# A change to a kernel

A Trainium2 kernel in raw Bass. Each change is traced through the code before it is run; then its result is given, and at the end why.

## The inputs

From the reference program:

~~~python
kernel_name = 'mk_adaln_ffn_d4_seqx_r8_746b77'
~~~

The reference program's inputs, by name, type and shape:

~~~text
x: float32 [64, 32, 512]
itok_B_8_3872: int32 [64]
itok_B_1_14: int32 [64]
itok_B_0_7: int32 [64]
itok_B_9_3973: int32 [64]
L0_cond_log_dt: float32 [32]
L0_cond_C: float32 [32, 64, 2]
L0_cond_log_A_real: float32 [32, 64]
L0_cond_A_imag: float32 [32, 64]
L0_cond_D: float32 [32]
L0_ffn_weight_fp8: float8_e4m3fn [512, 512]
L0_ffn_weight_scale: float32 [1]
L1_cond_weight: float32 [16, 512, 512]
L1_ffn_w1: float32 [1376, 512]
L1_ffn_w2: float32 [1376, 512]
L1_ffn_w3: float32 [512, 1376]
L2_cond_W: float32 [512, 512]
L2_cond_Wr: float32 [8, 512]
L2_cond_A: float32 [8, 16, 512]
L2_cond_B: float32 [8, 512, 16]
L2_ffn_Wq: float32 [64, 512]
L2_ffn_Wr: float32 [48, 64]
L2_ffn_aux_keys: float32 [128, 64]
L2_ffn_aux_values: float32 [128, 512]
L2_ffn_Wvd: float32 [32, 512]
L2_ffn_Wvu: float32 [512, 32]
L2_ffn_Wu1: float32 [128, 512]
L2_ffn_bu1: float32 [128]
L2_ffn_Wu2: float32 [1, 128]
L2_ffn_bu2: float32 [1]
L2_ffn_gate_w1: float32 []
L2_ffn_gate_bias: float32 []
L2_ffn_log_rel: float32 [128]
L3_cond_conv_w: float32 [1, 1, 5]
L3_ffn_W: float32 [512, 512]
L3_ffn_b: float32 [512]
L3_ffn_A: float32 [512, 32]
L3_ffn_Bmat: float32 [32, 512]
L3_ffn_LiMEs: float32 [8, 32]
~~~

## The kernel

This version passes the check below. Parts that the changes do not touch are left out, as marked.

~~~python
import numpy as np
import concourse.bass as bass
from concourse import mybir
from contextlib import ExitStack
f32 = mybir.dt.float32
f16 = mybir.dt.float16
bf16 = mybir.dt.bfloat16
i32 = mybir.dt.int32
u8 = mybir.dt.uint8
u16 = mybir.dt.uint16
ALU = mybir.AluOpType
ACT = mybir.ActivationFunctionType
AX = mybir.AxisListType
P = 128
NB, S, D = 64, 32, 512
TOK = NB * S
DC = D // P
TB = 4
TW = TOK // TB
NT = TW // P
TT = TOK // P
MODES = 64
LA, LC = 16, 32
PAD = P
KROW = PAD + D
GH = 2
HG = S // GH
ADAPT = 16
GB = 8
NGR = (NB + ADAPT * (GB - 1)) // GB
HID = 1376
HCH = [min(P, HID - P * c) for c in range((HID + P - 1) // P)]
NH = len(HCH)
E, R = 8, 16
BOT, RDIM, NSLOT, VB = 64, 48, 128, 32
RANK = 32
BLK = 64
HALF = 1408
SENT = 6
CMULT = 67
ANCH = TOK // 2
# ... lines 42 to 45 left out
BOUNDS = ((NF4[:-1] + NF4[1:]) * np.float32(0.5)).astype(np.float32)
STEPS = (NF4[1:] - NF4[:-1]).astype(np.float32)
STEEP = 2.0 ** 40
ROUND = float(1.5 * 2 ** 23)
# ... lines 50 to 52 left out
TWO_PI = 2 * np.pi
PI_A = float(np.float32(6.28125))
PI_B = float(np.float32(np.round((TWO_PI - 6.28125) * 2 ** 21) / 2 ** 21))
PI_C = float(np.float32(TWO_PI - 6.28125 - PI_B))
C_ID = 0
C_MUL = C_ID + P
C_PH = C_MUL + CMULT
C_IOTA = C_PH + CMULT
C_L = C_IOTA + P
C_LREV = C_L + DC
C_PCOL = C_LREV + DC
C_BND = C_PCOL + 1
C_COLS = C_BND + len(BOUNDS)
# ... lines 66 to 83 left out
def build(nc, A, out):
    ctx = ExitStack()
    with ctx:
        def sb(name, shape, dt=f32):
            return ctx.enter_context(nc.sbuf_tensor(name, shape, dt))
        ps = ctx.enter_context(nc.psum_tensor("ps", [P, 8, 512], f32))
        kpad = nc.dram_tensor("kpad", [S, KROW], f32, kind="Internal")
        X = sb("X", [P, DC, TOK])
# ... lines 92 to 94 left out
        Y = yf.rearrange("p (c n) -> p c n", c=DC)
        uf = Up[:, :, :].rearrange("p c n -> p (c n)")
        uc = uf[:, 0:DC * TOK].rearrange("p (c n) -> p c n", c=DC)
        T = sb("T", [P, 2, GH, D])
# ... lines 99 to 146 left out
        order = sb("order", [1, NB + ADAPT + 1 + NGR], i32)
        WS = w3f[:, 0:2 * DC * D].rearrange("p (s c o) -> p s c o", s=2, c=DC)
# ... lines 149 to 156 left out
        wvd = tail[:, 1920:2048].rearrange("p (c o) -> p c o", c=DC)
        avT = acc[:, 0:512].rearrange("p (c o) -> p c o", c=DC)
# ... lines 159 to 162 left out
        akT = sb("akT", [BOT + 1, NSLOT])
# ... lines 164 to 173 left out
        limT = sb("limT", [RANK, E])
# ... lines 175 to 180 left out
        def cut(n, parts=P):
            a = free[0]
            free[0] += n
            assert free[0] <= DC * TOK
            return uf[0:parts, a:a + n]
        def tiles(n, k, parts=P):
            return cut(n * k, parts).rearrange("p (t k) -> p t k", t=n)
# ... lines 188 to 196 left out
        v2, bm, aT = cut(D), cut(D, RANK), cut(D, RANK)
        PR = w1f[:, 0:TT * NSLOT].rearrange("p (t k) -> p t k", t=TT)
        PT = w1f[:, 2048:4096]
        w48 = w1f[:, 5120:5120 + DC * (RANK + 2 * E)].rearrange("p (c k) -> p c k", c=DC)
        w16 = w48[:, :, RANK:]
        ZW = RANK + 2 * E
# ... lines 203 to 212 left out
        wT = w3f[0:E, 2048:3072]
        l3w = w3f[:, 3584:5632].rearrange("p (c o) -> p c o", c=DC)
        var = sb("var", [P, TT, 2])
        lv = sb("lv", [P, TT])
        lvs = sb("lvs", [P, 2])
        lrn = sb("lrn", [P, TT])
        den = sb("den", [P, TT])
        gq = sb("gq", [P, 6, TT])
        s = {}
        for n in """g_u g_xs d_nrm m_ready m_used l_xt g_used g_nrm d_rmx g_dq g_step a_fo g_x2 l_cst l_s4 l_w0 l_u l_x l_len l_ids l_kpad l_strip0 l_strip1 l_raw0 l_raw1 l_wa0 l_wa1 l_late l_prep l_l3w
                l_sml l_diag l_out d_b p_b d_sl
                v_step a_step d_ones d_mask g_mask d_ang a_ang d_pp p_k d_k d_w0 p_conv d_conv p_ffn0 d_x1
                d_oneh p_ord d_ord p_ad ad_out  d_dq p_qt a_qt p_gu a_silu d_h p_down d_x2
                p_prep a_v1 p_v2 prep_done p_lg d_gl a_ge d_gate p_ha a_ha p_gx d_hg p_c2 a_c2 g_xc
                p_tr d_st p_q a_q p_rq a_rq p_gup a_gu p_lr a_lr p_sc d_am a_pr a_lv p_lv a_sg d_un a_gt
                d_pn p_pt a_pt p_aux d_x3 p_y d_ys a_yg d_gex p_gb d_c3 p_z a_z p_sl d_mx g_mx d_lg3 a_e3 d_th a_mk
                d_w3 p_wt a_wt p_pm d_zp p_o d_o""".split():
            s[n] = ctx.enter_context(nc.semaphore(n))
        block = ctx.enter_context(nc.Block())
        UNITS = [(1, c) for c in range(NH)] + [(3, q) for q in range(4)]
        NU = len(UNITS)
        PARTS = 3 * NU
        LV = (len(NF4) - 1) // 3
        assert LV * 3 == len(BOUNDS)
        BANKS0 = [4, 5, 0, 1, 2, 3]
        QB = np.cumsum([0] + [2 if k == 1 else (NH + 3) // 4 for k, _ in UNITS]).tolist()
        K_CONV = np.cumsum([2 if g in (7, 15) else 1 for g in range(HG)]).tolist()
        K_FFN0 = (K_CONV[-1] + np.cumsum([2, 1, 2, 1])).tolist()
        K_AD = [min(K_FFN0[-1] + a + 1, 39) for a in range(ADAPT)]
        K_UP = [max(39, min(39 + n, PARTS)) for n in range(NH)]
        assert K_UP[-1] == PARTS and K_AD[-1] == 39
        W3_FIRST = NH
        def shared(k):
            return k < K_FFN0[-1] or k >= K_AD[8]
        def split_cols(k):
            w = unit_shape(k // 3)[1]
            return w - w // 8 // 32 * 32 if shared(k) else w
        def pool_norm(u):
            return u > 0 and shared(3 * u - 2)
        def pool_scale(u):
            return shared(3 * u + 2)
        def normed(eng, u):
            if pool_norm(u):
                eng.wait_ge(s["g_nrm"], sum(pool_norm(i) for i in range(u + 1)))
            else:
                eng.wait_ge(s["d_nrm"], sum(not pool_norm(i) for i in range(u + 1)))
        def parts_of(K, i, first=0):
            return range(K[i - 1] if i else first, K[i])
        def units_between(a, b):
            return [u for u in range(NU) if a < 3 * u + 3 <= b]
        def turns_conv(g):
            if g == 0:
                return []
            return units_between(K_CONV[g - 2] if g >= 2 else 0, K_CONV[g - 1]) + (
                units_between(K_CONV[g - 1], K_CONV[g]) if g == HG - 1 else [])
        def turns_ffn0(tb):
            return units_between(K_FFN0[tb - 1] if tb else K_CONV[-1], K_FFN0[tb])
        def turns_ad(a):
            if a == 0:
                return []
            return [u for u in units_between(K_AD[a - 2] if a >= 2 else K_FFN0[-1], K_AD[a - 1]) if u < W3_FIRST]
        TURN_UP = {0: [W3_FIRST + 1], 5: [W3_FIRST + 2], 8: [W3_FIRST + 3]}
        def unit_shape(u):
            return (HCH[UNITS[u][1]], 2 * D) if UNITS[u][0] == 1 else (P, HALF)
        def acc_of(u):
            return acc if u % 2 == 0 else tf if u >= 7 else xtail
        def banks_before(u):
            return QB[u - 1] if u >= 2 else 0
# ... lines 281 to 301 left out
        def g_levels(m):
            return sum(shared(i // LV) for i in range(m + 1))
        def tok(tb):
            return slice(tb * TW, (tb + 1) * TW)
        def tile(tb, t):
            return slice(tb * TW + t * P, tb * TW + (t + 1) * P)
        @block.sync
        def _(sp):
# ... lines 310 to 348 left out
            sp.dma_start(kv[:, PAD:KROW].rearrange("h (a c) -> a h c", a=LA), ksb).then_inc(s["l_kpad"], 16)
            sp.wait_ge(s["l_kpad"], 32)
            for g in range(HG):
                if g >= 2:
# ... lines 353 to 356 left out
                if g == 1:
                    xT = A["xT"].rearrange("(c p) n -> p c n", p=P)
                    sp.dma_start(X[:, 0:DC - 1, :], xT[:, 0:DC - 1, :]).then_inc(s["l_x"], 16)
                    sp.dma_start(X[:, DC - 1, 0:TOK - HALF], xT[:, DC - 1, 0:TOK - HALF]).then_inc(s["l_x"], 16)
                    sp.wait_ge(s["d_w0"], 1)
                    load_unit(1)
# ... lines 363 to 366 left out
            sp.wait_ge(s["p_qt"], QB[6])
            sp.dma_start(xtail, xT[:, DC - 1, TOK - HALF:]).then_inc(s["l_xt"], 16)
            for u in units_between(K_CONV[-1], K_FFN0[-2]):
                load_unit(u + 2)
# ... lines 371 to 386 left out
            for u in units_between(K_AD[-3], K_AD[-1]):
                load_unit(u + 2)
            sp.wait_ge(s["m_ready"], 15 * NU)
            sp.wait_ge(s["g_used"], g_levels(15 * NU - 1))
            for dst, name in ((l2a, "l2a"), (l2u, "wu1"), (l2q, "wq"), (wvd, "wvd")):
                sp.dma_start(dst, A[name].rearrange("(c p) o -> p c o", p=P)).then_inc(s["l_late"], 16)
            sp.dma_start(l2b, A["l2b"]).then_inc(s["l_late"], 16)
            sp.wait_ge(s["p_qt"], QB[NU])
            sp.dma_start(l2w, A["l2w"].rearrange("(c p) o -> p c o", p=P)).then_inc(s["l_late"], 16)
            sp.dma_start(avT, A["avT"].rearrange("(c p) o -> p c o", p=P)).then_inc(s["l_prep"], 16)
            sp.dma_start(wvu, A["wvu"]).then_inc(s["l_prep"], 16)
            sp.wait_ge(s["p_down"], TB * NH)
            sp.wait_ge(s["d_x2"], NB // 8)
            sp.wait_ge(s["g_x2"], NB - NB // 8)
            sp.dma_start(bm, A["bmat"]).then_inc(s["l_prep"], 16)
            sp.dma_start(aT, A["l3aT"]).then_inc(s["l_prep"], 16)
            sp.dma_start(w48[:, :, 0:RANK], A["l3a"].rearrange("(c p) o -> p c o", p=P)).then_inc(s["l_l3w"], 16)
            sp.dma_start(l3w, A["l3w"].rearrange("(c p) o -> p c o", p=P)).then_inc(s["l_l3w"], 16)
            sp.dma_start(diag, A["diag"]).then_inc(s["l_diag"], 16)
            for n in range(TB * DC):
                tb, oc = n // DC, n % DC
                sp.wait_ge(s["d_o"], n + 1)
                sp.dma_start(out[oc * P:(oc + 1) * P, tok(tb)], X[:, oc, tok(tb)]).then_inc(s["l_out"], 16)
            sp.wait_ge(s["l_out"], 16 * TB * DC)
        @block.gpsimd
        def _(pool):
            pool.dma_start(idc_i[:, :], A["ids"].rearrange("(n a) -> n a", a=1)).then_inc(s["l_ids"], 16)
            pool.dma_start(idr_i[:, :], A["ids"].partition_broadcast(NB)).then_inc(s["l_ids"], 16)
            for dst, src in ((l2r[:, :, :], A["wr"].rearrange("(c p) o -> p c o", p=P)), (rq48[:, :], A["wrq"]),
                             (akT[0:BOT, :], A["akT"]),
# ... lines 417 to 425 left out
                             (lc_i[:, :], A["len3"].rearrange("(n a) -> n a", a=1))):
                pool.dma_start(dst, src).then_inc(s["l_sml"], 16)
            for q in range(4):
                src = A["lang"][q]
                pool.dma_start(lan_i[q * S:(q + 1) * S, :], src.partition_broadcast(S)).then_inc(s["l_sml"], 16)
            pool.wait_ge(s["d_mask"], 1)
            for c in range(DC):
                pool.wait_ge(s["l_u"], 16 * DC)
                v = uc[:, c, :].rearrange("p (h b) -> p h b", b=NB)
                nc.gpsimd.tensor_tensor(v, v, mrev[:, c:c + 1, :].to_broadcast([P, S, NB]), ALU.mult
                                        ).then_inc(s["g_u"], 1)
            count = [0]
            def link(ins):
                count[0] += 1
                ins.then_inc(s["g_step"], 1)
                pool.wait_ge(s["g_step"], count[0])
            def levels(k):
                u = k // 3
                h, w = unit_shape(u)
                w0_ = split_cols(k)
                if w0_ == w:
                    return
                ac = acc_of(u)[0:h, w0_:w]
                normed(pool, u)
                if k % 3 == 0 and banks_before(u):
                    pool.wait_ge(s["p_qt"], banks_before(u))
                elif k % 3 and not shared(k - 1):
                    pool.wait_ge(s["m_used"], LV * k)
                for i in range(LV * (k % 3), LV * (k % 3 + 1)):
                    dst = lstep[0:h, 0:w - w0_] if i else ac
                    link(nc.gpsimd.tensor_scalar(dst, raw[0:h, u % 2, w0_:w], float(BOUNDS[i]), float(STEPS[i]),
                                                 ALU.is_gt, ALU.mult))
                    if i:
                        last = nc.gpsimd.tensor_tensor(ac, ac, dst, ALU.add)
                    else:
                        last = nc.gpsimd.tensor_scalar(ac, ac, float(NF4[0]), None, ALU.add)
                    last.then_inc(s["g_used"], 1)
                    pool.wait_ge(s["g_used"], g_levels(15 * u + i))
                if k % 3 == 1 and u + 1 < NU:
                    v = u + 1
                    h, w = unit_shape(v)
                    pool.wait_ge(s["d_rmx"], v + 1)
                    r = raw[0:h, v % 2, 0:w].rearrange("p (n k) -> p n k", k=BLK)
                    nc.gpsimd.tensor_tensor(r, r, rmax[0:h, 0:w // BLK].unsqueeze(2).to_broadcast([h, w // BLK, BLK]),
                                            ALU.mult).then_inc(s["g_nrm"], 1)
                    pool.wait_ge(s["g_nrm"], sum(pool_norm(i) for i in range(v + 1)))
                if k % 3 == 2 and pool_scale(u):
                    pool.wait_ge(s["m_used"], 15 * (u + 1))
                    acb = acc_of(u)[0:h, 0:w].rearrange("p (n k) -> p n k", k=BLK)
                    nc.gpsimd.tensor_tensor(acb, acb, amax[0:h, u % 2, 0:w // BLK].unsqueeze(2).to_broadcast(
                        [h, w // BLK, BLK]), ALU.mult).then_inc(s["g_dq"], 1)
            for k in range(K_FFN0[-1]):
                levels(k)
            pool.wait_ge(s["d_ord"], 1)
            pool.wait_ge(s["d_x1"], TB * DC)
            with pool.Fori(0, NB) as t:
                b = pool.value_load(order[0:1, bass.ds(t, 1)], min_val=0, max_val=NB - 1)
                pool.tensor_copy(Y[:, :, bass.ds(t * S, S)], X[:, :, bass.ds(b * S, S)]).then_inc(s["g_xs"], 1)
            nc.gpsimd.memset(Yp[:, DC * TOK:], 0.0).then_inc(s["g_xs"], GB)
            for k in range(K_FFN0[-1], PARTS):
                levels(k)
            for tb in range(TB):
                pool.wait_ge(s["a_fo"], tb + 1)
                n_ = TW // S if tb < TB - 1 else TW // S // 2
                with pool.Fori(0, n_) as t:
                    b = pool.value_load(order[0:1, bass.ds(t + tb * (TW // S), 1)], min_val=0, max_val=NB - 1)
                    pool.tensor_tensor(X[:, :, bass.ds(b * S, S)], X[:, :, bass.ds(b * S, S)],
                                       Up[:, :, bass.ds(t * S + tb * TW, S)], ALU.add).then_inc(s["g_x2"], 1)
            for tb in range(TB):
                pool.wait_ge(s["a_c2"], tb + 1)
                pool.wait_ge(s["p_c2"], tb + 1)
                nc.gpsimd.tensor_tensor(X[:, :, tok(tb)], X[:, :, tok(tb)], Y[:, :, tok(tb)], ALU.add
                                        ).then_inc(s["g_xc"], 1)
            pool.wait_ge(s["d_mx"], 1)
            nc.gpsimd.partition_all_reduce(gm4, mx4, P, bass.bass_isa.ReduceOp.absmax).then_inc(s["g_mx"], 1)
        NSML = 16 * 20
        @block.scalar
        def _(act):
# ... lines 504 to 507 left out
            def levels(k):
                u = k // 3
                h, w = unit_shape(u)
                normed(act, u)
                for i in range(LV * (k % 3), LV * (k % 3 + 1)):
                    m = 15 * u + i
                    if m >= 2:
                        act.wait_ge(s["m_used"], m - 1)
                    nc.scalar.activation(above[0:h, m % 2, 0:split_cols(k)], raw[0:h, u % 2, 0:split_cols(k)], ACT.Relu,
                                         scale=STEEP, bias=cst[0:h, C_BND + i:C_BND + i + 1]).then_inc(s["m_ready"], 1)
            def evac_quant(u):
                for m, pairs in enumerate(quant_dests(u)):
                    act.wait_ge(s["p_qt"], QB[u] + m + 1)
                    for dst, src in pairs:
                        last = nc.scalar.activation(dst, src, ACT.Copy)
                    last.then_inc(s["a_qt"], 1)
            def step(k):
                levels(k)
                if k % 3 == 0 and k:
                    evac_quant(k // 3 - 1)
# ... lines 528 to 532 left out
            for a in range(ADAPT):
# ... lines 534 to 537 left out
                with act.If(lo < hi), act.Fori(lo, hi) as g:
                    t = act.value_load(order[0:1, bass.ds(g + (NB + ADAPT + 1), 1)], min_val=0, max_val=NB - 1)
                    act.wait_ge(s["p_ad"], g + 2)
                    act.activation(Up[:, :, bass.ds(t * S, GB * S)],
                                   gslot[:, bass.ds(g % 2, 1), :, :].rearrange("p a c n -> p (a c) n"),
                                   ACT.Copy).then_inc(s["ad_out"], 1)
                for u in turns_ad(a):
                    evac_quant(u)
            evac_quant(W3_FIRST)
            def layer1_out(tb):
                act.wait_ge(s["p_down"], (tb + 1) * NH)
                nc.scalar.activation(Up[:, :, tok(tb)], ps[:, 4:8, :], ACT.Copy).then_inc(s["a_fo"], 1)
            for n in range(TB * NH):
                h = HCH[n % NH]
# ... lines 552 to 558 left out
                    act.wait_ge(s["d_h"], n - 1)
                nc.scalar.activation(sg[n % 2][0:h, :], ps[0:h, n % 2, :], ACT.Silu).then_inc(s["a_silu"], 1)
                if n in TURN_UP:
                    evac_quant(TURN_UP[n][0])
            layer1_out(TB - 2)
            layer1_out(TB - 1)
            act.wait_ge(s["p_prep"], 1)
            nc.scalar.activation(v1, ps[0:VB, 1, 0:NSLOT], ACT.Copy).then_inc(s["a_v1"], 1)
            nc.scalar.activation(rk[0:RDIM, :], ps[0:RDIM, 0, 0:NSLOT], ACT.Copy,
                                 scale=float(RDIM ** -0.5)).then_inc(s["prep_done"], 1)
            nc.scalar.activation(w16[:, :, E:2 * E], ps[:, 2, 0:DC * E].rearrange("p (c e) -> p c e", c=DC),
                                 ACT.Copy).then_inc(s["prep_done"], 1)
            act.wait_ge(s["p_v2"], 1)
            nc.scalar.activation(v2, ps[:, 3, :], ACT.Copy).then_inc(s["prep_done"], 1)
            def gates(tb):
                act.wait_ge(s["p_ha"], tb + 1)
                if tb:
                    act.wait_ge(s["d_hg"], tb)
                nc.scalar.activation(ha, ps[:, 0, :], ACT.Copy).then_inc(s["a_ha"], 1)
                act.wait_ge(s["d_gl"], tb + 1)
                nc.scalar.activation(ge, ge, ACT.Exp).then_inc(s["a_ge"], 1)
            gates(0)
            for tb in range(TB):
                act.wait_ge(s["p_c2"], tb + 1)
                nc.scalar.activation(Y[:, :, tok(tb)], ps[:, 4:8, :], ACT.Copy).then_inc(s["a_c2"], 1)
                if tb + 1 < TB:
                    gates(tb + 1)
                act.wait_ge(s["p_q"], tb + 1)
                if tb:
                    act.wait_ge(s["p_sc"], tb)
                nc.scalar.activation(qT[0:BOT, :], ps[0:BOT, 0, :], ACT.Copy).then_inc(s["a_q"], 1)
                act.wait_ge(s["p_rq"], tb + 1)
                nc.scalar.activation(rqT[0:RDIM, :], ps[0:RDIM, 1, :], ACT.Copy).then_inc(s["a_rq"], 1)
                act.wait_ge(s["p_gup"], tb + 1)
                nc.scalar.activation(gu, ps[:, 4, :], ACT.Gelu_apprx_tanh, bias=bu1[:, 0:1]).then_inc(s["a_gu"], 1)
                act.wait_ge(s["p_lr"], tb + 1)
                nc.scalar.activation(lrn[:, tb * NT:(tb + 1) * NT], ps[:, 5, 0:NT], ACT.Copy).then_inc(s["a_lr"], 1)
                act.wait_ge(s["d_am"], tb + 1)
                for t in range(NT):
# ... lines 598 to 607 left out
            def gate3(tb):
                act.wait_ge(s["d_ys"], tb + 1)
                nc.scalar.activation(ysm[:, 2, 0:S], ysm[:, 1, 0:S], ACT.Sigmoid).then_inc(s["a_yg"], 1)
            for tb in range(TB):
                act.wait_ge(s["p_pt"], tb + 1)
                nc.scalar.activation(PT[:, tok(tb)], ps[:, tb % 2, :], ACT.Copy).then_inc(s["a_pt"], 1)
                if tb >= 2:
                    gate3(tb - 2)
            gate3(TB - 2)
            gate3(TB - 1)
            for tb in range(TB):
                act.wait_ge(s["p_z"], tb + 1)
                nc.scalar.activation(zt[:, tok(tb)], ps[0:RANK + 2 * E, 2, :], ACT.Copy).then_inc(s["a_z"], 1)
            act.wait_ge(s["d_lg3"], 1)
            nc.scalar.activation(pr3, lg3, ACT.Exp).then_inc(s["a_e3"], 1)
            act.wait_ge(s["d_th"], 1)
            nc.scalar.activation(mk3, mk3, ACT.Sigmoid, scale=2.0).then_inc(s["a_mk"], 1)
            for k in range(2):
                act.wait_ge(s["p_wt"], k + 1)
                nc.scalar.activation(wT[:, k * 512:(k + 1) * 512], ps[0:E, 2 + k, :], ACT.Copy).then_inc(s["a_wt"], 1)
        @block.tensor
        def _(pe):
            def mm(o, l, r, start, stop, **kw):
                return nc.tensor.matmul(o, l, r, start=start, stop=stop, **kw)
# ... lines 632 to 641 left out
            def turn_unit(u):
                kind, c = UNITS[u]
                if pool_scale(u):
                    pe.wait_ge(s["g_dq"], sum(pool_scale(i) for i in range(u + 1)))
                else:
                    pe.wait_ge(s["d_dq"], sum(not pool_scale(i) for i in range(u + 1)))
                n = QB[u]
                acc = acc_of(u)
                groups = []
                if kind == 1:
                    h = HCH[c]
                    for m in range(2):
                        groups.append([(ps[:, 6 + (n + m) % 2, k * P:k * P + h],
                                        acc[0:h, m * D + k * P:m * D + (k + 1) * P], h) for k in range(DC)])
                else:
                    o = (c % 2) * (HALF - HID)
                    for m, c0 in enumerate(range(0, NH, 4)):
                        groups.append([(ps[0:HCH[i], 6 + (n + m) % 2, (i - c0) * P:(i - c0 + 1) * P],
                                        acc[:, o + i * P:o + i * P + HCH[i]], P) for i in range(c0, min(c0 + 4, NH))])
                for m, group in enumerate(groups):
                    if n + m >= 2:
                        pe.wait_ge(s["a_qt"], n + m - 1)
                    else:
                        pe.wait_ge(s["d_k"], 1)
                    for dst, src, h in group:
                        last = nc.tensor.transpose(dst, src, ident[0:h, 0:h])
                    last.then_inc(s["p_qt"], 1)
            pe.wait_ge(s["g_u"], DC)
            for g in range(HG):
                pe.wait_ge(s[f"l_strip{g % 2}"], 16 * (g // 2 + 1))
# ... lines 672 to 686 left out
            for n in range(TB * DC):
                tb, oc = n // DC, n % DC
                if n >= len(BANKS0):
                    pe.wait_ge(s["d_x1"], n - len(BANKS0) + 1)
                for c in range(DC):
                    last = mm(ps[:, BANKS0[n % len(BANKS0)], :], w0[:, c, oc * P:(oc + 1) * P], Y[:, c, tok(tb)], c == 0, c == DC - 1)
                last.then_inc(s["p_ffn0"], 1)
                if oc == DC - 1:
                    for u in turns_ffn0(tb):
                        turn_unit(u)
            pe.wait_ge(s["ad_out"], 2)
            pe.sem_inc(s["p_ad"], 1)
            for a in range(ADAPT):
                pe.wait_ge(s[f"l_wa{a % 2}"], 16 * (a // 2 + 1))
                lo = pe.value_load(order[0:1, NB + a:NB + a + 1], min_val=0, max_val=NGR)
                hi = pe.value_load(order[0:1, NB + a + 1:NB + a + 2], min_val=0, max_val=NGR)
                with pe.If(lo < hi), pe.Fori(lo, hi) as g:
                    t = pe.value_load(order[0:1, bass.ds(g + (NB + ADAPT + 1), 1)], min_val=0, max_val=NB - 1)
                    pe.wait_ge(s["ad_out"], g + 1)
                    pe.wait_ge(s["g_xs"], t + GB)
                    for oc in range(DC):
                        for c in range(DC):
                            last = mm(gslot[:, bass.ds(g % 2, 1), oc, :].rearrange("p a n -> p (a n)"),
                                      WS[:, a % 2, c, oc * P:(oc + 1) * P],
                                      Yp[:, bass.ds(t * S + c * TOK, GB * S)], c == 0, c == DC - 1)
                    last.then_inc(s["p_ad"], 1)
                for u in turns_ad(a):
                    turn_unit(u)
            pe.wait_ge(s["ad_out"], hi + 2)
            def up(n):
                tb, c, h = n // NH, n % NH, HCH[n % NH]
                if n < NH:
                    pe.wait_ge(s["a_qt"], QB[n + 1])
                if n >= 2:
                    pe.wait_ge(s["d_h"], n - 1)
                for w, bk in ((W1T, n % 2), (W2T, 2 + n % 2)):
                    for k in range(DC):
                        last = mm(ps[0:h, bk, :], w[:, k, c * P:c * P + h], Up[:, k, tok(tb)], k == 0, k == DC - 1)
                last.then_inc(s["p_gu"], 1)
            def down(n):
                tb, c, h = n // NH, n % NH, HCH[n % NH]
                pe.wait_ge(s["d_h"], n + 1)
                if c == 0 and tb:
                    pe.wait_ge(s["a_fo"], tb)
                for oc in range(DC):
                    last = mm(ps[:, 4 + oc, :], W3T[0:h, c, oc * P:(oc + 1) * P], hs[0:h, c, :], c == 0, c == NH - 1)
                last.then_inc(s["p_down"], 1)
            turn_unit(W3_FIRST)
            for n in range(NH):
                up(n)
                for u in TURN_UP.get(n, []):
                    turn_unit(u)
            pe.wait_ge(s["a_qt"], QB[NU])
            for n in range(TB * NH):
                down(n)
                if n + NH < TB * NH:
                    up(n + NH)
            pe.wait_ge(s["l_sml"], NSML)
            pe.wait_ge(s["l_prep"], 64)
            pe.wait_ge(s["l_late"], 16 * 6)
            pe.wait_ge(s["a_silu"], TB * NH)
            pe.wait_ge(s["d_h"], TB * NH)
            mm(ps[0:RDIM, 0, 0:NSLOT], rq48[:, :], akT[0:BOT, :], True, True)
            for c in range(DC):
                mm(ps[0:VB, 1, 0:NSLOT], wvd[:, c, :], avT[:, c, :], c == 0, c == DC - 1)
            for c in range(DC):
                last = mm(ps[:, 2, c * E:(c + 1) * E], aT[:, c * P:(c + 1) * P], limT[:, :], True, True)
            last.then_inc(s["p_prep"], 1)
            pe.wait_ge(s["a_v1"], 1)
            mm(ps[:, 3, :], v1, wvu, True, True).then_inc(s["p_v2"], 1)
            pe.wait_ge(s["prep_done"], 4)
            pe.wait_ge(s["d_x2"], NB // 8)
            pe.wait_ge(s["g_x2"], NB - NB // 8)
            def gates(tb):
                if tb >= 2:
                    pe.wait_ge(s["a_rq"], tb - 1)
                    pe.wait_ge(s["a_q"], tb - 1)
                for t in range(NT):
                    for c in range(DC):
                        last = mm(ps[:, 1, t * E:(t + 1) * E], X[:, c, tile(tb, t)], l2r[:, c, :], c == 0, c == DC - 1)
                last.then_inc(s["p_lg"], 1)
                for c in range(DC):
                    last = mm(ps[:, 0, :], l2a[:, c, :], X[:, c, tok(tb)], c == 0, c == DC - 1)
                last.then_inc(s["p_ha"], 1)
            gates(0)
            for tb in range(TB):
                for oc in range(DC):
                    if tb:
                        if oc == 0:
                            pe.wait_ge(s["a_gu"], tb)
                        if oc == 1:
                            pe.wait_ge(s["a_lr"], tb)
                        if oc == 2:
                            pe.wait_ge(s["d_am"], tb)
                    for c in range(DC):
                        mm(ps[:, 4 + oc, :], l2w[:, c, oc * P:(oc + 1) * P], X[:, c, tok(tb)], c == 0, False)
                pe.wait_ge(s["d_gate"], tb + 1)
                if tb:
                    pe.wait_ge(s["d_st"], NT * tb)
                for t in range(NT):
                    last = nc.tensor.transpose(ps[:, 2, t * P:(t + 1) * P],
                                               gt[:, t, :], ident)
                last.then_inc(s["p_gx"], 1)
                pe.wait_ge(s["d_hg"], tb + 1)
                for oc in range(DC):
                    last = mm(ps[:, 4 + oc, :], l2b[:, oc * P:(oc + 1) * P], hgx, False, True)
                last.then_inc(s["p_c2"], 1)
                if tb + 1 < TB:
                    gates(tb + 1)
                pe.wait_ge(s["a_c2"], tb + 1)
                if tb + 1 < TB:
                    pe.wait_ge(s["a_ha"], tb + 2)
                for c in range(DC):
                    last = mm(ps[0:BOT, 0, :], l2q[:, c, :], Y[:, c, tok(tb)], c == 0, c == DC - 1)
                last.then_inc(s["p_q"], 1)
                for c in range(DC):
                    last = mm(ps[:, 4, :], l2u[:, c, :], Y[:, c, tok(tb)], c == 0, c == DC - 1)
                last.then_inc(s["p_gup"], 1)
                pe.wait_ge(s["a_q"], tb + 1)
                if tb + 1 < TB:
                    pe.wait_ge(s["d_gl"], tb + 2)
                mm(ps[0:RDIM, 1, :], rq48[:, :], qT[0:BOT, :], True, True).then_inc(s["p_rq"], 1)
                for t in range(NT):
                    if tb or t >= 2:
                        pe.wait_ge(s["d_st"], NT * tb + t - 1)
                    for c in range(DC):
                        last = nc.tensor.transpose(ps[:, 3 - t % 2, c * P:(c + 1) * P], Y[:, c, tile(tb, t)], ident)
                    last.then_inc(s["p_tr"], 1)
                pe.wait_ge(s["a_rq"], tb + 1)
                for t in range(NT):
                    mm(ps[:, 6, t * NSLOT:(t + 1) * NSLOT], rqT[:, t * P:(t + 1) * P], rk[:, :], True, True)
                    last = mm(ps[:, 7, t * NSLOT:(t + 1) * NSLOT], qT[:, t * P:(t + 1) * P], akT[:, :], True, True)
                last.then_inc(s["p_sc"], 1)
                pe.wait_ge(s["a_gu"], tb + 1)
                for t in range(NT):
                    last = mm(ps[:, 5, t:t + 1], gu[:, t * P:(t + 1) * P], wu2[:, :], True, True)
                last.then_inc(s["p_lr"], 1)
            pe.wait_ge(s["a_lv"], 1)
            mm(ps[:, 0, 0:1], ones[:, :], lvs[:, 0:1], True, True).then_inc(s["p_lv"], 1)
            pe.wait_ge(s["d_pn"], 1)
            def masked_sums(tb):
                pe.wait_ge(s["d_x3"], tb + 1)
                if tb >= 2:
                    pe.wait_ge(s["d_ys"], tb - 1)
                for c in range(DC):
                    last = mm(ps[0:NB, 2 + tb % 2, :], mnat[:, c, :], X[:, c, tok(tb)], c == 0, c == DC - 1)
                last.then_inc(s["p_y"], 1)
# ... lines 834 to 840 left out
                if tb:
                    pe.wait_ge(s["d_x3"], tb)
                for oc in range(DC):
                    last = mm(ps[:, 4 + oc, :], v2[:, oc * P:(oc + 1) * P], PT[:, tok(tb)], True, True)
                last.then_inc(s["p_aux"], 1)
                if tb:
                    masked_sums(tb - 1)
            masked_sums(TB - 1)
            pe.wait_ge(s["l_l3w"], 32)
            pe.wait_ge(s["prep_done"], 4)
            def spread_gate(tb):
                pe.wait_ge(s["d_gex"], tb + 1)
                if tb >= 2:
                    pe.wait_ge(s["d_c3"], tb - 1)
                mm(ps[:, tb % 2, :], ones[0:NB, :], gex[tb], True, True).then_inc(s["p_gb"], 1)
            spread_gate(0)
            for tb in range(TB):
                if tb + 1 < TB:
                    spread_gate(tb + 1)
# ... lines 860 to 888 left out
            for tb in range(TB):
# ... lines 890 to 894 left out
                for oc in range(DC):
                    if tb:
                        pe.wait_ge(s["d_o"], (tb - 1) * DC + oc + 1)
                    if oc == 0:
                        pe.wait_ge(s["d_zp"], tb + 1)
                    mm(ps[:, 4 + oc, :], bm[:, oc * P:(oc + 1) * P], zp[tb % 2], True, True).then_inc(s["p_o"], 1)
        @block.vector
        def _(dve):
            V = nc.vector
            count = [0]
            def link(ins):
                count[0] += 1
                ins.then_inc(s["v_step"], 1)
                dve.wait_ge(s["v_step"], count[0])
            def tt(o, a, b, op):
                link(V.tensor_tensor(o, a, b, op))
            def ts(o, a, x, y, op0, op1):
                link(V.tensor_scalar(o, a, x, y, op0, op1))
            def stt(o, a, x, b, op0, op1):
                link(V.scalar_tensor_tensor(out=o, in0=a, scalar=x, in1=b, op0=op0, op1=op1))
# ... lines 915 to 994 left out
            def cmul(xr, xi, ar, ai, br, bi):
                tt(t1, ar, br, ALU.mult)
                tt(t2, ai, bi, ALU.mult)
                tt(xr, t1, t2, ALU.subtract)
                tt(t1, ar, bi, ALU.mult)
                tt(t2, ai, br, ALU.mult)
                tt(xi, t1, t2, ALU.add)
# ... lines 1002 to 1060 left out
            def levels(k):
                u = k // 3
                h, w = unit_shape(u)
                ac = acc_of(u)[0:h, 0:split_cols(k)]
                if k % 3 and k and shared(k - 1) and not shared(k):
                    dve.wait_ge(s["g_used"], g_levels(LV * k - 1))
                if k % 3 == 0 and banks_before(u):
                    dve.wait_ge(s["p_qt"], banks_before(u))
                if k % 3 == 1 and u + 1 < NU:
                    start_unit(u + 1)
                for i in range(LV * (k % 3), LV * (k % 3 + 1)):
                    m = 15 * u + i
                    dve.wait_ge(s["m_ready"], m + 1)
                    src = above[0:h, m % 2, 0:split_cols(k)]
                    if i == 0:
                        V.tensor_scalar(ac, src, float(STEPS[0]), float(NF4[0]), ALU.min, ALU.add
                                        ).then_inc(s["m_used"], 1)
                    else:
                        V.scalar_tensor_tensor(out=ac, in0=src, scalar=float(STEPS[i]), in1=ac,
                                               op0=ALU.min, op1=ALU.add).then_inc(s["m_used"], 1)
                    dve.wait_ge(s["m_used"], m + 1)
                if k % 3 == 2 and not pool_scale(u):
                    nb = w // BLK
                    if g_levels(LV * k + LV - 1):
                        dve.wait_ge(s["g_used"], g_levels(LV * k + LV - 1))
                    acb = acc_of(u)[0:h, 0:w].rearrange("p (n k) -> p n k", k=BLK)
                    V.tensor_tensor(acb, acb, amax[0:h, u % 2, 0:nb].unsqueeze(2).to_broadcast([h, nb, BLK]), ALU.mult
                                    ).then_inc(s["d_dq"], 1)
                    dve.wait_ge(s["d_dq"], sum(not pool_scale(i) for i in range(u + 1)))
            def conv_out(g):
                dve.wait_ge(s["p_conv"], g + 1)
                V.tensor_tensor(Y.rearrange("p c (b s) -> p c s b", s=S)[:, :, g * GH:(g + 1) * GH, :],
                                ps[:, g % 4, :].rearrange("p (c k b) -> p c k b", c=DC, k=GH),
                                mnat[:, :, :].unsqueeze(2).to_broadcast([P, DC, GH, NB]), ALU.mult
                                ).then_inc(s["d_conv"], 1)
            start_unit(0)
            for g in range(HG):
                for k in parts_of(K_CONV, g):
                    levels(k)
                conv_out(g)
            dve.wait_ge(s["l_x"], 32)
            for n in range(TB * DC):
                tb, oc = n // DC, n % DC
                if oc == 0:
                    for k in parts_of(K_FFN0, tb, K_CONV[-1]):
                        levels(k)
                dve.wait_ge(s["p_ffn0"], n + 1)
                if tb:
                    dve.wait_ge(s["l_xt"], 16)
                V.scalar_tensor_tensor(out=X[:, oc, tok(tb)], in0=ps[:, BANKS0[n % len(BANKS0)], :], scalar=wsc[:, 0:1],
                                       in1=X[:, oc, tok(tb)], op0=ALU.mult, op1=ALU.add).then_inc(s["d_x1"], 1)
            dve.wait_ge(s["d_conv"], HG)
            for c in range(DC):
                link(V.tensor_scalar(mnat[:, c, :], lenf[:, 1, :], cst[:, C_L + c:C_L + c + 1], None, ALU.is_gt))
            for a in range(ADAPT):
                for k in parts_of(K_AD, a, K_FFN0[-1]):
                    levels(k)
            dve.wait_ge(s["l_sml"], NSML)
            link(V.tensor_copy(lan[:, :], lan_i[:, :]))
            tt(lbias[:, :, :], cst[:, C_IOTA:C_IOTA + E].unsqueeze(1).to_broadcast([P, TT, E]),
               lan[:, :].unsqueeze(2).to_broadcast([P, TT, E]), ALU.is_equal)
# ... lines 1122 to 1124 left out
            def hidden(n):
                h = HCH[n % NH]
                dve.wait_ge(s["a_silu"], n + 1)
                if n >= NH:
                    dve.wait_ge(s["p_down"], n - NH + 1)
                V.tensor_tensor(hs[0:h, n % NH, :], sg[n % 2][0:h, :], ps[0:h, 2 + n % 2, :], ALU.mult
                                ).then_inc(s["d_h"], 1)
# ... lines 1132 to 1135 left out
            for n in range(TB * NH):
                if n + NH < TB * NH:
                    hidden(n + NH)
            dve.wait_ge(s["a_fo"], TB)
            with dve.Fori(NB - NB // 8, NB) as t:
                b = dve.value_load(order[0:1, bass.ds(t, 1)], min_val=0, max_val=NB - 1)
                dve.tensor_tensor(X[:, :, bass.ds(b * S, S)], X[:, :, bass.ds(b * S, S)],
                                  Up[:, :, bass.ds(t * S, S)], ALU.add).then_inc(s["d_x2"], 1)
            dve.wait_ge(s["g_x2"], NB - NB // 8)
            dve.wait_ge(s["d_x2"], NB // 8)
            for i in range(SENT):
                link(V.memset(repl[:, :, 2 + i:3 + i], -1e30 * (i + 1)))
                link(V.memset(vals[:, :, E + i:E + i + 1], -1e30 * (i + 1)))
            link(V.memset(rqT[:, :], 1.0))
            link(V.memset(qT[BOT:BOT + 1, :], 1.0))
            dve.wait_ge(s["l_l3w"], 32)
            link(V.tensor_copy(w16[:, :, 0:E], l3w[:, :, 0:E]))
            dve.wait_ge(s["p_prep"], 1)
            V.tensor_scalar(akT[0:BOT, :], akT[0:BOT, :], float(BOT ** -0.5), None, ALU.mult).then_inc(s["prep_done"], 1)
            def gates(tb):
                dve.wait_ge(s["p_lg"], tb + 1)
                tt(vals[:, :, 0:E], ps[:, 1, 0:NT * E].rearrange("p (t e) -> p t e", e=E),
                   lbias[:, tb * NT:(tb + 1) * NT, :], ALU.add)
                for t in range(NT):
                    link(V.max(top[:, t, :], vals[:, t, 0:E]))
                link(V.tensor_copy(repl[:, :, 0:2], top[:, :, 0:2]))
                V.tensor_tensor(ge, vals[:, :, 0:E], top[:, :, 0:1].to_broadcast([P, NT, E]), ALU.subtract
                                ).then_inc(s["d_gl"], 1)
                for t in range(NT):
                    link(V.match_replace(vrep[:, t, 0:E + SENT], repl[:, t, :], vals[:, t, 0:E + SENT], -3e38))
                ts(gs, vrep[:, :, 0:E], -2e38, None, ALU.is_lt, ALU.bypass)
                dve.wait_ge(s["a_ge"], tb + 1)
                tt(gs, gs, ge, ALU.mult)
                link(V.tensor_reduce(z4[:, 0, :], gs, AX.X, ALU.add))
                link(V.reciprocal(z4[:, 1, :], z4[:, 0, :]))
                ts(z4[:, 2, :], z4[:, 1, :], 2.0, None, ALU.mult, ALU.bypass)
                tt(gs, gs, z4[:, 2, :].unsqueeze(2).to_broadcast([P, NT, E]), ALU.mult)
                V.tensor_copy(gt.rearrange("p t (e r) -> p t e r", e=E), gs.unsqueeze(3).to_broadcast([P, NT, E, R])
                              ).then_inc(s["d_gate"], 1)
            gates(0)
            for tb in range(TB):
                dve.wait_ge(s["a_ha"], tb + 1)
                dve.wait_ge(s["p_gx"], tb + 1)
                if tb:
                    dve.wait_ge(s["p_c2"], tb)
                V.tensor_tensor(hgx, ha, ps[:, 2, :], ALU.mult).then_inc(s["d_hg"], 1)
                if tb + 1 < TB:
                    gates(tb + 1)
                for t in range(NT):
                    dve.wait_ge(s["p_tr"], tb * NT + t + 1)
# ... lines 1186 to 1197 left out
                tt(am, am, ps[:, 7, :].rearrange("p (t k) -> p t k", t=NT), ALU.add)
                V.tensor_reduce(nmx, am, AX.X, ALU.max, negate=True).then_inc(s["d_am"], 1)
                dve.wait_ge(s["d_am"], tb + 1)
            V.tensor_copy(lvs[:, 1:2], ones[:, 0:1]).then_inc(s["d_st"], 1)
# ... lines 1202 to 1216 left out
            tt(gq[:, 4, :], gq[:, 4, :], gq[:, 3, :], ALU.mult)
            V.tensor_tensor(PR, PR, gq[:, 4, :].unsqueeze(2).to_broadcast([P, TT, NSLOT]), ALU.mult).then_inc(s["d_pn"], 1)
            dve.wait_ge(s["l_diag"], 16)
            link(V.memset(ysm[:, :, :], 0.0))
# ... lines 1221 to 1242 left out
            def gated(tb):
                dve.wait_ge(s["p_gb"], tb + 1)
                V.tensor_tensor(Y[:, :, tok(tb)], X[:, :, tok(tb)], ps[:, tb % 2, :].unsqueeze(1).to_broadcast([P, DC, TW]),
                                ALU.mult).then_inc(s["d_c3"], 1)
# ... lines 1247 to 1290 left out
            def ranks(tb):
                dve.wait_ge(s["p_pm"], tb + 1)
                if tb >= 2:
                    dve.wait_ge(s["p_o"], (tb - 1) * DC)
                V.scalar_tensor_tensor(out=zp[tb % 2], in0=ps[0:RANK, tb % 2, :], scalar=0.5, in1=zt[0:RANK, tok(tb)],
                                       op0=ALU.mult, op1=ALU.mult).then_inc(s["d_zp"], 1)
# ... lines 1297 to 1302 left out
def kernel(**inputs):
# ... lines 1304 to 1334 left out
    arrays, A = {}, {}
    for name, a in lay.items():
        a = _np.ascontiguousarray(a)
        arrays[f"in_{name}"] = a
        A[name] = nc.dram_tensor(f"in_{name}", a.shape, _mybir.dt.from_np(a.dtype), kind="ExternalInput").ap()
    out = nc.dram_tensor("out_T", (D, TOK), f32, kind="ExternalOutput").ap()
# ... lines 1341 to 1344 left out
~~~

## The check

Each version is built for the chip and then run in the instruction-level simulator with its race detector on. The run must end, and the outputs must be finite and agree with the reference within bounds. A version can fail by a data race, a semaphore race, a deadlock, NaN or inf, wrong values, a read of memory that it has not written, or a refusal by the build. The simulator fills memory that was never written with NaN and refuses most reads of bytes that still belong to an earlier tile. The race detector takes semaphore waits and drains, with what follows from them, as order. Queue order serves between TensorE's matmuls and transposes, except in the row-tile case below; on another engine it does not order a compute instruction's write after an earlier compute instruction's read, whatever the distance. It also counts as data races, when nothing orders them, two engines on one PSUM bank and 32-partition quadrant, reads included; two matmuls from different row tiles of one tiling mode into one bank and quadrant; and two Pool instructions in which different Q7 cores both read or both write the same 16 partitions, the cores being counted from each operand's start partition. A wait on an engine's compute instruction covers its earlier compute instructions. Most reads of SBUF or PSUM bytes last written under another tensor's name are refused, padding included.

## Change 1, to the kernel above

~~~diff
--- before.py
+++ after.py
@@ -219,11 +219,11 @@
         den = sb("den", [P, TT])
         gq = sb("gq", [P, 6, TT])
         s = {}
-        for n in """g_u g_xs d_nrm m_ready m_used l_xt g_used g_nrm d_rmx g_dq g_step a_fo g_x2 l_cst l_s4 l_w0 l_u l_x l_len l_ids l_kpad l_strip0 l_strip1 l_raw0 l_raw1 l_wa0 l_wa1 l_late l_prep l_l3w
+        for n in """g_u g_xs d_nrm m_ready m_used l_xt g_used g_nrm d_xs p_w16 a_rk a_v2 l_l3 a_w16 d_w16 d_ak d_rmx g_dq g_step a_fo g_x2 l_cst l_s4 l_w0 l_u l_x l_len l_ids l_kpad l_strip0 l_strip1 l_raw0 l_raw1 l_wa0 l_wa1 l_late l_prep l_l3w
                 l_sml l_diag l_out d_b p_b d_sl
                 v_step a_step d_ones d_mask g_mask d_ang a_ang d_pp p_k d_k d_w0 p_conv d_conv p_ffn0 d_x1
                 d_oneh p_ord d_ord p_ad ad_out  d_dq p_qt a_qt p_gu a_silu d_h p_down d_x2
-                p_prep a_v1 p_v2 prep_done p_lg d_gl a_ge d_gate p_ha a_ha p_gx d_hg p_c2 a_c2 g_xc
+                p_prep a_v1 p_v2 p_lg d_gl a_ge d_gate p_ha a_ha p_gx d_hg p_c2 a_c2 g_xc
                 p_tr d_st p_q a_q p_rq a_rq p_gup a_gu p_lr a_lr p_sc d_am a_pr a_lv p_lv a_sg d_un a_gt
                 d_pn p_pt a_pt p_aux d_x3 p_y d_ys a_yg d_gex p_gb d_c3 p_z a_z p_sl d_mx g_mx d_lg3 a_e3 d_th a_mk
                 d_w3 p_wt a_wt p_pm d_zp p_o d_o""".split():
@@ -234,6 +234,7 @@
         PARTS = 3 * NU
         LV = (len(NF4) - 1) // 3
         assert LV * 3 == len(BOUNDS)
+        DP = 4
         BANKS0 = [4, 5, 0, 1, 2, 3]
         QB = np.cumsum([0] + [2 if k == 1 else (NH + 3) // 4 for k, _ in UNITS]).tolist()
         K_CONV = np.cumsum([2 if g in (7, 15) else 1 for g in range(HG)]).tolist()
@@ -398,8 +399,8 @@
             sp.wait_ge(s["p_down"], TB * NH)
             sp.wait_ge(s["d_x2"], NB // 8)
             sp.wait_ge(s["g_x2"], NB - NB // 8)
-            sp.dma_start(bm, A["bmat"]).then_inc(s["l_prep"], 16)
-            sp.dma_start(aT, A["l3aT"]).then_inc(s["l_prep"], 16)
+            sp.dma_start(bm, A["bmat"]).then_inc(s["l_l3"], 16)
+            sp.dma_start(aT, A["l3aT"]).then_inc(s["l_l3"], 16)
             sp.dma_start(w48[:, :, 0:RANK], A["l3a"].rearrange("(c p) o -> p c o", p=P)).then_inc(s["l_l3w"], 16)
             sp.dma_start(l3w, A["l3w"].rearrange("(c p) o -> p c o", p=P)).then_inc(s["l_l3w"], 16)
             sp.dma_start(diag, A["diag"]).then_inc(s["l_diag"], 16)
@@ -478,7 +479,7 @@
                 levels(k)
             pool.wait_ge(s["d_ord"], 1)
             pool.wait_ge(s["d_x1"], TB * DC)
-            with pool.Fori(0, NB) as t:
+            with pool.Fori(DP, NB) as t:
                 b = pool.value_load(order[0:1, bass.ds(t, 1)], min_val=0, max_val=NB - 1)
                 pool.tensor_copy(Y[:, :, bass.ds(t * S, S)], X[:, :, bass.ds(b * S, S)]).then_inc(s["g_xs"], 1)
             nc.gpsimd.memset(Yp[:, DC * TOK:], 0.0).then_inc(s["g_xs"], GB)
@@ -565,11 +566,11 @@
             act.wait_ge(s["p_prep"], 1)
             nc.scalar.activation(v1, ps[0:VB, 1, 0:NSLOT], ACT.Copy).then_inc(s["a_v1"], 1)
             nc.scalar.activation(rk[0:RDIM, :], ps[0:RDIM, 0, 0:NSLOT], ACT.Copy,
-                                 scale=float(RDIM ** -0.5)).then_inc(s["prep_done"], 1)
-            nc.scalar.activation(w16[:, :, E:2 * E], ps[:, 2, 0:DC * E].rearrange("p (c e) -> p c e", c=DC),
-                                 ACT.Copy).then_inc(s["prep_done"], 1)
+                                 scale=float(RDIM ** -0.5)).then_inc(s["a_rk"], 1)
             act.wait_ge(s["p_v2"], 1)
-            nc.scalar.activation(v2, ps[:, 3, :], ACT.Copy).then_inc(s["prep_done"], 1)
+            act.wait_ge(s["d_x2"], NB // 8)
+            act.wait_ge(s["g_x2"], NB - NB // 8)
+            nc.scalar.activation(v2, ps[:, 3, :], ACT.Copy).then_inc(s["a_v2"], 1)
             def gates(tb):
                 act.wait_ge(s["p_ha"], tb + 1)
                 if tb:
@@ -578,6 +579,9 @@
                 act.wait_ge(s["d_gl"], tb + 1)
                 nc.scalar.activation(ge, ge, ACT.Exp).then_inc(s["a_ge"], 1)
             gates(0)
+            act.wait_ge(s["p_w16"], 1)
+            nc.scalar.activation(w16[:, :, E:2 * E], ps[:, 3, 0:DC * E].rearrange("p (c e) -> p c e", c=DC),
+                                 ACT.Copy).then_inc(s["a_w16"], 1)
             for tb in range(TB):
                 act.wait_ge(s["p_c2"], tb + 1)
                 nc.scalar.activation(Y[:, :, tok(tb)], ps[:, 4:8, :], ACT.Copy).then_inc(s["a_c2"], 1)
@@ -696,6 +700,7 @@
                         turn_unit(u)
             pe.wait_ge(s["ad_out"], 2)
             pe.sem_inc(s["p_ad"], 1)
+            pe.wait_ge(s["d_xs"], DP)
             for a in range(ADAPT):
                 pe.wait_ge(s[f"l_wa{a % 2}"], 16 * (a // 2 + 1))
                 lo = pe.value_load(order[0:1, NB + a:NB + a + 1], min_val=0, max_val=NGR)
@@ -703,7 +708,7 @@
                 with pe.If(lo < hi), pe.Fori(lo, hi) as g:
                     t = pe.value_load(order[0:1, bass.ds(g + (NB + ADAPT + 1), 1)], min_val=0, max_val=NB - 1)
                     pe.wait_ge(s["ad_out"], g + 1)
-                    pe.wait_ge(s["g_xs"], t + GB)
+                    pe.wait_ge(s["g_xs"], t + GB - DP)
                     for oc in range(DC):
                         for c in range(DC):
                             last = mm(gslot[:, bass.ds(g % 2, 1), oc, :].rearrange("p a n -> p (a n)"),
@@ -742,19 +747,18 @@
                 if n + NH < TB * NH:
                     up(n + NH)
             pe.wait_ge(s["l_sml"], NSML)
-            pe.wait_ge(s["l_prep"], 64)
+            pe.wait_ge(s["l_prep"], 32)
             pe.wait_ge(s["l_late"], 16 * 6)
             pe.wait_ge(s["a_silu"], TB * NH)
             pe.wait_ge(s["d_h"], TB * NH)
             mm(ps[0:RDIM, 0, 0:NSLOT], rq48[:, :], akT[0:BOT, :], True, True)
             for c in range(DC):
-                mm(ps[0:VB, 1, 0:NSLOT], wvd[:, c, :], avT[:, c, :], c == 0, c == DC - 1)
-            for c in range(DC):
-                last = mm(ps[:, 2, c * E:(c + 1) * E], aT[:, c * P:(c + 1) * P], limT[:, :], True, True)
+                last = mm(ps[0:VB, 1, 0:NSLOT], wvd[:, c, :], avT[:, c, :], c == 0, c == DC - 1)
             last.then_inc(s["p_prep"], 1)
             pe.wait_ge(s["a_v1"], 1)
             mm(ps[:, 3, :], v1, wvu, True, True).then_inc(s["p_v2"], 1)
-            pe.wait_ge(s["prep_done"], 4)
+            pe.wait_ge(s["a_rk"], 1)
+            pe.wait_ge(s["a_fo"], TB)
             pe.wait_ge(s["d_x2"], NB // 8)
             pe.wait_ge(s["g_x2"], NB - NB // 8)
             def gates(tb):
@@ -780,6 +784,12 @@
                             pe.wait_ge(s["d_am"], tb)
                     for c in range(DC):
                         mm(ps[:, 4 + oc, :], l2w[:, c, oc * P:(oc + 1) * P], X[:, c, tok(tb)], c == 0, False)
+                if tb == 0:
+                    pe.wait_ge(s["l_l3"], 32)
+                    pe.wait_ge(s["a_v2"], 1)
+                    for c in range(DC):
+                        last = mm(ps[:, 3, c * E:(c + 1) * E], aT[:, c * P:(c + 1) * P], limT[:, :], True, True)
+                    last.then_inc(s["p_w16"], 1)
                 pe.wait_ge(s["d_gate"], tb + 1)
                 if tb:
                     pe.wait_ge(s["d_st"], NT * tb)
@@ -809,10 +819,13 @@
                 for t in range(NT):
                     if tb or t >= 2:
                         pe.wait_ge(s["d_st"], NT * tb + t - 1)
+                    else:
+                        pe.wait_ge(s["a_w16"], 1)
                     for c in range(DC):
                         last = nc.tensor.transpose(ps[:, 3 - t % 2, c * P:(c + 1) * P], Y[:, c, tile(tb, t)], ident)
                     last.then_inc(s["p_tr"], 1)
                 pe.wait_ge(s["a_rq"], tb + 1)
+                pe.wait_ge(s["d_ak"], 1)
                 for t in range(NT):
                     mm(ps[:, 6, t * NSLOT:(t + 1) * NSLOT], rqT[:, t * P:(t + 1) * P], rk[:, :], True, True)
                     last = mm(ps[:, 7, t * NSLOT:(t + 1) * NSLOT], qT[:, t * P:(t + 1) * P], akT[:, :], True, True)
@@ -847,7 +860,7 @@
                     masked_sums(tb - 1)
             masked_sums(TB - 1)
             pe.wait_ge(s["l_l3w"], 32)
-            pe.wait_ge(s["prep_done"], 4)
+            pe.wait_ge(s["d_w16"], 1)
             def spread_gate(tb):
                 pe.wait_ge(s["d_gex"], tb + 1)
                 if tb >= 2:
@@ -1109,6 +1122,10 @@
                     dve.wait_ge(s["l_xt"], 16)
                 V.scalar_tensor_tensor(out=X[:, oc, tok(tb)], in0=ps[:, BANKS0[n % len(BANKS0)], :], scalar=wsc[:, 0:1],
                                        in1=X[:, oc, tok(tb)], op0=ALU.mult, op1=ALU.add).then_inc(s["d_x1"], 1)
+            dve.wait_ge(s["d_x1"], TB * DC)
+            with dve.Fori(0, DP) as t:
+                b = dve.value_load(order[0:1, bass.ds(t, 1)], min_val=0, max_val=NB - 1)
+                dve.tensor_copy(Y[:, :, bass.ds(t * S, S)], X[:, :, bass.ds(b * S, S)]).then_inc(s["d_xs"], 1)
             dve.wait_ge(s["d_conv"], HG)
             for c in range(DC):
                 link(V.tensor_scalar(mnat[:, c, :], lenf[:, 1, :], cst[:, C_L + c:C_L + c + 1], None, ALU.is_gt))
@@ -1148,10 +1165,8 @@
                 link(V.memset(vals[:, :, E + i:E + i + 1], -1e30 * (i + 1)))
             link(V.memset(rqT[:, :], 1.0))
             link(V.memset(qT[BOT:BOT + 1, :], 1.0))
-            dve.wait_ge(s["l_l3w"], 32)
-            link(V.tensor_copy(w16[:, :, 0:E], l3w[:, :, 0:E]))
             dve.wait_ge(s["p_prep"], 1)
-            V.tensor_scalar(akT[0:BOT, :], akT[0:BOT, :], float(BOT ** -0.5), None, ALU.mult).then_inc(s["prep_done"], 1)
+            V.tensor_scalar(akT[0:BOT, :], akT[0:BOT, :], float(BOT ** -0.5), None, ALU.mult).then_inc(s["d_ak"], 1)
             def gates(tb):
                 dve.wait_ge(s["p_lg"], tb + 1)
                 tt(vals[:, :, 0:E], ps[:, 1, 0:NT * E].rearrange("p (t e) -> p t e", e=E),
@@ -1173,6 +1188,8 @@
                 V.tensor_copy(gt.rearrange("p t (e r) -> p t e r", e=E), gs.unsqueeze(3).to_broadcast([P, NT, E, R])
                               ).then_inc(s["d_gate"], 1)
             gates(0)
+            dve.wait_ge(s["l_l3w"], 32)
+            V.tensor_copy(w16[:, :, 0:E], l3w[:, :, 0:E]).then_inc(s["d_w16"], 1)
             for tb in range(TB):
                 dve.wait_ge(s["a_ha"], tb + 1)
                 dve.wait_ge(s["p_gx"], tb + 1)
~~~

### Trace

**Step 1, hunks in order.**
- Semaphore list: adds d_xs, p_w16, a_rk, a_v2, l_l3, a_w16, d_w16, d_ak and drops prep_done.
- Constant: DP = 4.
- sync: the loads of `bm` and `aT` count on l_l3 instead of l_prep.
- Pool: the copy loop into Y starts at DP.
- ScalarE prep: `rk` counts a_rk. The w16 copy is removed here. `v2` waits for d_x2 and g_x2, then counts a_v2.
- ScalarE: the w16 copy now comes after gates(0), reading bank 3 and counting a_w16.
- TensorE: waits d_xs >= 4. The group wait becomes `t + GB - DP`.
- TensorE prep: l_prep 32. The aT product leaves bank 2. prep_done 4 gives way to a_rk and a_fo.
- TensorE tb == 0: the aT product goes to bank 3 and counts p_w16.
- TensorE: a_w16 before transposes t = 0, 1, d_ak before scores, d_w16 before the last phase.
- VectorE: new loop for slots 0..3 of Y.
- VectorE prep: akT counts d_ak. The w16 copy of l3w moves after gates(0) and counts d_w16.

**Step 2, counts for the split copy.** Pool now makes 60 increments of g_xs, then the memset adds GB = 8, total 68. A group at t reads slots t..t+7.
- t = 0: the wait is 4, so Pool slots 4..7 are in, and slots 0..3 come from `pe.wait_ge(s["d_xs"], DP)`.
- t = 20: the wait is 24, slots 4..27.
- t = 56: the wait is 60, slots 4..63.
- t = 57: the wait is 61, which only the memset can meet. Its window passes the end of chunk c into chunk c+1's first slots, or the pad for c = 3.
- t = 63: the wait is 67, at most 68.

Slots 0..3 of every chunk are covered by d_xs. No hang and no early read.

**Step 3, the new VectorE writes to Y.** Are earlier readers of Y finished? TensorE reads Y in the ffn0 products. VectorE waited for `p_ffn0, n + 1` up to 16 before each X update, and the new `dve.wait_ge(s["d_x1"], TB * DC)` waits for all sixteen X writes, so the X reads are fresh too. Its own conv_out writes are earlier VectorE instructions, which that wait covers. Pool writes slots 4..63 and the pad, so bytes are disjoint. The operands are fp32 SBUF [128, 4, 32], legal on VectorE. Sharing SBUF ports with Pool only blocks one of them.

**Step 4, `order` on VectorE.** The new loop loads `order` with no d_ord wait. The lines writing it are left out, but the name d_ord marks a VectorE increment, and Pool must see it before its own loop. The code from the ffn0 loop to the adapter loop is printed without it, so the write sits earlier on VectorE, and the d_x1 wait covers it. The claim rests on that naming.

**Step 5, later writers of X and Y.** Pool's `X += Up` waits a_fo, which follows p_down, which follows TensorE's d_xs wait. The VectorE reads of X are therefore ordered before it. ScalarE's write `Y[:, :, tok(tb)]` waits p_c2 on the same chain.

**Step 6, prep running earlier.** l_prep now has two printed increments, avT and wvu: 32, and the wait is 32. Formerly 64 also implied that the X additions were done. What does the early part write? Banks 0 and 1 were read by Silu, and `a_silu, TB * NH` closes those. Bank 3 was read by `hidden`, closed by `d_h, TB * NH`. Banks 4..7 were read by layer1_out, and the new `a_fo, TB` stands before the l2w products. In SBUF, `v2` is a cut of Up, still being read by the X additions. ScalarE waits for d_x2 8 and g_x2 56 before writing it, which covers both adders. The allocations of `v1` and `rk` are left out. Nothing printed puts them in Up, though this is the place where a lost wait could matter. aT and bm also lie in Up, and their loads still follow d_x2 and g_x2.

**Step 7, banks after prep.** gates(0) writes bank 1 (read by the v1 copy, closed by a_v1) and bank 0 (read by the rk copy, closed by a_rk). At tb = 0 the aT product writes bank 3 after `a_v2, 1`, when v2 has been evacuated. Bank 2 receives gt transposes; its last reader was `hidden`. Transpose t = 0 writes bank 3 - 0 = 3, ordered after ScalarE's read by a_w16. t = 1 writes bank 2, whose reader produced d_hg, already awaited. t = 2 and 3 wait d_st 1 and 2. For tb >= 1 the d_st branch always runs. Open accumulations in banks 4..7 are untouched by a start in bank 3. The four aT products share the same partitions 0..31 as contraction rows, so they are one row tile. The Trainium skill's PSUM page says a first matmul clears bits, not data, over its bank; four complete groups in disjoint columns lose nothing.

**Step 8, readers of what prep_done guarded.** rk: a_rk. v2: a_v2, awaited by TensorE at tb = 0. akT: `d_ak, 1` before the score products. w16 second half: a_w16, awaited at t = 0. First half: d_w16 before the last phase. bm: l_l3 32 was awaited at tb = 0. Does dropping VectorE's part of prep_done unorder the memsets of rqT and qT against ScalarE's later writes? ScalarE waits `d_gl, 1` in gates(0), and that VectorE instruction follows both linked memsets. TensorE's read of the ones rows follows d_gate. That holds.

**Step 9, the moved w16 copies.** ScalarE writes columns E..2E-1, VectorE 0..E-1, and the l3a load writes the RANK columns before them: disjoint bytes. w1f's layer-one readers are TensorE `up` products, finished before p_prep. The source l3w is waited with `l_l3w, 32`. Aliases in lines 203 to 212 are left out, but w48 already had to survive gates(0) in the earlier position.

**Step 10, cycles.** TensorE gates(0) needs a_rk, a_fo 4, d_x2 and g_x2, none of which needs later TensorE work. ScalarE's v2 needs p_v2, issued before. ScalarE gates(0) needs p_ha and d_gl. TensorE then needs l_l3 and a_v2, and emits p_w16 before waiting d_gate. VectorE reaches d_gate from a_ge. ScalarE reaches a_w16 from p_w16 before p_c2, and TensorE waits a_w16 only after p_c2. VectorE's l_l3w wait depends on sync, which is past its x2 waits by then. No cycle. Semaphores grow by seven net on well under 200, below the 256 on the core, of which some are reserved.

**Step 11, weighing.** No printed line yields a fault. The riskiest new access is the write of v2 into Up's bytes, closed by `act.wait_ge(s["g_x2"], NB - NB // 8)` and the d_x2 wait beside it. Bank 3's reuse is closed by a_v2 and a_w16. What remains is the unseen placement of v1 and rk, and any unseen use of prep_done. The forecast is a pass.

Verdict before the run: it passes the check (chance of passing: 84 in 100).

### Result

The version passed the check.

## Why change 1 passed

A near version failed with a semaphore race:

~~~text
SemaphoreRace: SP (I-407) increments semaphore 135:l_prep from 32 to 48 and is not ordered after PE (I-6488)'s wait for it >= 32, which can be met by SP (I-402) (incremented it to 16), SP (I-403) (incremented it to 32) and also by SP (I-403) (incremented it to 32) and this update: on hardware the wait may pass after either.
~~~

From that version to this one:

~~~diff
--- before.py
+++ after.py
@@ -220,5 +220,5 @@
         gq = sb("gq", [P, 6, TT])
         s = {}
-        for n in """g_u g_xs d_nrm m_ready m_used l_xt g_used g_nrm d_xs p_w16 a_rk a_v2 a_w16 d_w16 d_ak d_rmx g_dq g_step a_fo g_x2 l_cst l_s4 l_w0 l_u l_x l_len l_ids l_kpad l_strip0 l_strip1 l_raw0 l_raw1 l_wa0 l_wa1 l_late l_prep l_l3w
+        for n in """g_u g_xs d_nrm m_ready m_used l_xt g_used g_nrm d_xs p_w16 a_rk a_v2 l_l3 a_w16 d_w16 d_ak d_rmx g_dq g_step a_fo g_x2 l_cst l_s4 l_w0 l_u l_x l_len l_ids l_kpad l_strip0 l_strip1 l_raw0 l_raw1 l_wa0 l_wa1 l_late l_prep l_l3w
                 l_sml l_diag l_out d_b p_b d_sl
                 v_step a_step d_ones d_mask g_mask d_ang a_ang d_pp p_k d_k d_w0 p_conv d_conv p_ffn0 d_x1
@@ -400,6 +400,6 @@
             sp.wait_ge(s["d_x2"], NB // 8)
             sp.wait_ge(s["g_x2"], NB - NB // 8)
-            sp.dma_start(bm, A["bmat"]).then_inc(s["l_prep"], 16)
-            sp.dma_start(aT, A["l3aT"]).then_inc(s["l_prep"], 16)
+            sp.dma_start(bm, A["bmat"]).then_inc(s["l_l3"], 16)
+            sp.dma_start(aT, A["l3aT"]).then_inc(s["l_l3"], 16)
             sp.dma_start(w48[:, :, 0:RANK], A["l3a"].rearrange("(c p) o -> p c o", p=P)).then_inc(s["l_l3w"], 16)
             sp.dma_start(l3w, A["l3w"].rearrange("(c p) o -> p c o", p=P)).then_inc(s["l_l3w"], 16)
@@ -786,5 +786,5 @@
                         mm(ps[:, 4 + oc, :], l2w[:, c, oc * P:(oc + 1) * P], X[:, c, tok(tb)], c == 0, False)
                 if tb == 0:
-                    pe.wait_ge(s["l_prep"], 64)
+                    pe.wait_ge(s["l_l3"], 32)
                     pe.wait_ge(s["a_v2"], 1)
                     for c in range(DC):
~~~

The change moves TensorE's preparation ahead of the `bm` and `aT` loads, so its wait drops from 64 to `pe.wait_ge(s["l_prep"], 32)`. Only two loads then count on l_prep: `avT` and `wvu`, 16 each. The loads of `bm` and `aT` are issued later, after the d_x2 and g_x2 waits, and nothing orders them after TensorE's wait for 32 or after the increments of `avT` and `wvu` that it counts. The lines that keep this right are the two that end in `.then_inc(s["l_l3"], 16)`, with `pe.wait_ge(s["l_l3"], 32)` before the `aT` product.

The near version left both loads on l_prep and waited there for 64. Its message names SP (I-407) raising l_prep from 32 to 48, unordered after PE (I-6488)'s wait for 32; I-407 is likely the `bm` load. The race is that different increments can meet the wait, because this update is ordered neither after the wait nor after the increments that the wait counted. The DMA page gives the mechanism: each engine of a DMA posts its own +1, and two DMAs in flight on one semaphore can fill a count before the earlier one has landed. With l_l3, l_prep ends at 32, so only `avT` and `wvu` can meet the wait; l_l3's wait for 32 takes both of its own loads.

On a chip. No chip run of this version is shown, and a pass in the simulator leaves that open.

The trace in hindsight. The forecast was right. Step 6 decides it: l_prep "now has two printed increments, avT and wvu: 32, and the wait is 32". It does not say what a third load on l_prep would do, and step 11 ranks `v2`'s write into Up as riskiest, not this split.

Step 10's count "Semaphores grow by seven net" holds: eight names are added (d_xs, p_w16, a_rk, a_v2, l_l3, a_w16, d_w16, d_ak) and one, prep_done, is removed.

Steps 4 (`order` written before the loop), 6 (placement of `v1` and `rk`) and 9 (aliases of w48) rested on left-out lines or names; the pass settles them for the simulator only.

To carry over. When a change lowers a wait on a DMA semaphore so that it passes before later loads are issued, check that those loads count on another semaphore, or are ordered after the lowered wait or after the increments that it counts.
